# A change to a kernel

A Trainium2 kernel in Tile for eight cores. Each change is traced through the code before it is run; then its result is given, and at the end why.

## The inputs

From the reference program:

~~~python
kernel_name = 'mk_adj_preln_d4_adj_r2_6e7de7'
~~~

The reference program's inputs, by name, type and shape, before any split over the cores:

~~~text
x: bfloat16 [1354, 256]
adj: bfloat16 [1354, 1354]
L0_gnn_t: bfloat16 [1]
L0_gnn_weight: bfloat16 [256, 256]
L1_gnn_W1: bfloat16 [256, 64]
L1_gnn_W2: bfloat16 [64, 64]
L1_gnn_W3: bfloat16 [256, 64]
L1_gnn_U1: bfloat16 [2, 256, 256]
L1_gnn_U2: bfloat16 [2, 256, 256]
L1_gnn_U3: bfloat16 [2, 256, 256]
L1_gnn_gamma: bfloat16 [256]
L1_gnn_beta: bfloat16 [256]
L2_gnn_Wq: bfloat16 [256, 2048]
L2_gnn_Wk: bfloat16 [256, 2048]
L2_gnn_Wv: bfloat16 [256, 2048]
L2_gnn_Wout: bfloat16 [2048, 256]
L3_gnn_W_sa: bfloat16 [256, 256]
L3_gnn_a_sa: bfloat16 [1, 512]
L3_gnn_W_gcnb: bfloat16 [256, 256]
L3_gnn_b_gcnb: bfloat16 [256]
L3_gnn_Wa: bfloat16 [1, 512]
L3_gnn_ba: bfloat16 [1]
L3_gnn_Wb: bfloat16 [1, 512]
L3_gnn_bb: bfloat16 [1]
~~~

## The kernel

This version passes the check below.

~~~python
from concourse import bass, mybir
BF = mybir.dt.bfloat16
F32 = mybir.dt.float32
I16 = mybir.dt.int16
A = mybir.AluOpType
ACT = mybir.ActivationFunctionType
AX = mybir.AxisListType
GROUPS = [list(range(8))]
N, D, H, W, B = 1354, 256, 88, 176, 11
NS = 8 * W
PADQ, PADV = 72, 16
MID = 2.0 ** -6
PARTS = [(0, 60), (60, 60), (120, 56)]
STARTS = [168 * c + (c + 1) // 4 for c in range(8)]
def input_shard_spec():
    return {}
def kernel(tc, ins, outs):
    nc = tc.nc
    pid = nc.partition_id()
    row0 = pid * 168 + (pid + 1) // 4
    off = pid * 10 - ((pid + 1) // 4) * 8
    V, S, G = nc.vector, nc.scalar, nc.gpsimd
    def order(i, after, cls="NoSync"):
        tc.add_manual_dep(i.ins, after.ins.name, mybir.DependencyInfo(getattr(mybir.DependencyClass, cls), mybir.DependencyReason.DATA), reason="placement")
    class T:
        last = None
        @classmethod
        def keep(cls, i):
            if cls.last is not None:
                order(i, cls.last)
            cls.last = i
            return i
        @classmethod
        def matmul(cls, *a, **k):
            return cls.keep(nc.tensor.matmul(*a, **k))
        @classmethod
        def transpose(cls, *a, **k):
            return cls.keep(nc.tensor.transpose(*a, **k))
    stack = []
    def enter(cm):
        stack.append(cm)
        return cm.__enter__()
    def leave():
        stack.pop().__exit__(None, None, None)
    sb = enter(tc.sbuf_pool(name="sb", bufs=1))
    wk = enter(tc.sbuf_pool(name="wk", bufs=2))
    dr = enter(tc.tile_pool(name="dr", bufs=1, space=bass.MemoryType.DRAM))
    p1 = enter(tc.tile_pool(name="p1", bufs=1, reuse_waits="tile"))
    ps = enter(tc.psum_pool(name="psA", bufs=1))
    mbufs = 3
    def bank(dt=F32, tag="m", bufs=None):
        bufs = bufs or mbufs
        return ps.tile([128, 512 if dt == F32 else 1024], dt, name=tag + ("b" if dt == BF else ""), tag=tag, bufs=bufs)
    adj = ins["adj"]
    xo = sb.tile([H, 2, D], BF, name="xo")
    nc.sync.dma_start(out=xo[:], in_=ins["x"][bass.ds(row0, W), :].rearrange("(h p) d -> p h d", h=2))
    adjc = p1.tile([H, 2, N], BF, name="adjc")
    nc.sync.dma_start(out=adjc[:], in_=adj[bass.ds(row0, W), :].rearrange("(h p) c -> p h c", h=2))
    w0 = p1.tile([128, 2, D], BF, name="w0")
    nc.sync.dma_start(out=w0[:], in_=ins["L0_gnn_weight"].rearrange("(k p) c -> p k c", p=128))
    tsb = p1.tile([128, 1], BF, name="tsb")
    nc.sync.dma_start(out=tsb[:], in_=ins["L0_gnn_t"][:].partition_broadcast(128))
    w1 = p1.tile([128, 2, 64], BF, name="w1")
    w3 = p1.tile([128, 2, 64], BF, name="w3")
    w2 = p1.tile([64, 64], BF, name="w2")
    nc.sync.dma_start(out=w1[:], in_=ins["L1_gnn_W1"].rearrange("(k p) c -> p k c", p=128))
    nc.sync.dma_start(out=w3[:], in_=ins["L1_gnn_W3"].rearrange("(k p) c -> p k c", p=128))
    nc.sync.dma_start(out=w2[:], in_=ins["L1_gnn_W2"][:, :])
    bulk = []
    def load(dst, src):
        bulk.append(nc.sync.dma_start(out=dst, in_=src))
    us = [p1.tile([128, 2, 2, D], BF, name="u" + nm) for nm in ("U1", "U2", "U3")]
    gam = p1.tile([H, D], BF, name="gam")
    bet = p1.tile([H, D], BF, name="bet")
    acol = p1.tile([128, 11, W], BF, name="acol")
    wq = sb.tile([128, 2, 2048], BF, name="wq")
    wkk = sb.tile([128, 2, 2048], BF, name="wkk")
    wv = sb.tile([128, 2, 2048], BF, name="wv")
    wout = sb.tile([128, 16, D], BF, name="wout")
    adjf = sb.tile([128, 11, N], BF, name="adjf")
    wsa = sb.tile([128, 2, D], BF, name="wsa")
    asa = sb.tile([128, 2, 2], BF, name="asa")
    wg = sb.tile([128, 2, D + 2], BF, name="wg")
    wab2 = sb.tile([128, 2, 2], BF, name="wab2")
    bab = sb.tile([H, 2], BF, name="bab")
    bgb = sb.tile([H, D], BF, name="bgb")
    def bulk_loads():
        load(acol[:, 0:10, :], adj[0:1280, bass.ds(row0, W)].rearrange("(t p) c -> p t c", p=128))
        load(acol[0:74, 10, :], adj[1280:1354, bass.ds(row0, W)])
        for u, nm in zip(us, ("U1", "U2", "U3")):
            load(u[:], ins["L1_gnn_" + nm].rearrange("s (k p) c -> p s k c", p=128))
        load(adjf[:, 0:5, :], adj[0:640, :].rearrange("(t p) c -> p t c", p=128))
        load(adjf[:, 5:10, :], adj[640:1280, :].rearrange("(t p) c -> p t c", p=128))
        load(adjf[0:74, 10, :], adj[1280:1354, :])
        load(gam[:], ins["L1_gnn_gamma"][:].partition_broadcast(H))
        load(bet[:], ins["L1_gnn_beta"][:].partition_broadcast(H))
        load(wkk[:], ins["L2_gnn_Wk"].rearrange("(k p) c -> p k c", p=128))
        load(wq[:], ins["L2_gnn_Wq"].rearrange("(k p) c -> p k c", p=128))
        load(wv[:], ins["L2_gnn_Wv"].rearrange("(k p) c -> p k c", p=128))
        load(wout[:], ins["L2_gnn_Wout"].rearrange("(k p) c -> p k c", p=128))
        load(wsa[:], ins["L3_gnn_W_sa"].rearrange("(k p) c -> p k c", p=128))
        for lr in range(2):
            for k in range(2):
                load(asa[:, k, lr:lr + 1], ins["L3_gnn_a_sa"][0:1, 256 * lr + 128 * k:256 * lr + 128 * k + 128].rearrange("o p -> p o"))
        load(wg[:, :, 0:D], ins["L3_gnn_W_gcnb"].rearrange("(k p) c -> p k c", p=128))
        for j, nm in enumerate(("L3_gnn_Wa", "L3_gnn_Wb")):
            for k in range(2):
                load(wg[:, k, D + j:D + j + 1], ins[nm][0:1, 128 * k:128 * k + 128].rearrange("o p -> p o"))
                load(wab2[:, k, j:j + 1], ins[nm][0:1, 256 + 128 * k:256 + 128 * k + 128].rearrange("o p -> p o"))
        load(bab[:, 0:1], ins["L3_gnn_ba"][:].partition_broadcast(H))
        load(bab[:, 1:2], ins["L3_gnn_bb"][:].partition_broadcast(H))
        load(bgb[:], ins["L3_gnn_b_gcnb"][:].partition_broadcast(H))
    zero = sb.tile([128, 512], BF, name="zero")
    V.memset(zero[:], 0.0)
    half = sb.tile([128, 2], F32, name="half")
    V.memset(half[:], -0.5)
    idf = sb.tile([128, 128], F32, name="idf")
    V.memset(idf[:], 0.0)
    G.affine_select(out=idf[:], in_=idf[:], compare_op=A.not_equal, fill=1.0, base=0, pattern=[[-1, 128]], channel_multiplier=1)
    idb = sb.tile([128, 128], BF, name="idb")
    ones = sb.tile([128, 128], BF, name="ones")
    xall = [p1.tile([128, B, D + 2], BF, name=f"xall{s}") for s in range(2)]
    ktall = [p1.tile([67, NS], BF, name=f"ktall{s}") for s in range(2)]
    qt = [p1.tile([67, W], BF, name=f"qt{s}") for s in range(2)]
    ET = p1.tile([128, B, 188], BF, name="ET")
    idx = p1.tile([128, 2, 64], BF, name="idx")
    mk = [p1.tile([128, B, n + 4], BF, name=f"mk{g}") for g, (_, n) in enumerate(PARTS)]
    hml = p1.tile([H, 2, 3], BF, name="hml")
    bits = p1.tile([128, 11, 128], BF, name="bits")
    dgs = [p1.tile([128, 64], BF, name=f"dg{g}") for g in range(3)]
    offd = p1.tile([128, 68], BF, name="offd")
    def later_constants():
        def mset(ap, v):
            order(V.memset(ap, v), ln0)
        order(V.tensor_copy(idb[:], idf[:]), ln0)
        for s in range(2):
            mset(xall[s][:, :, D:D + 1], 1.0)
            mset(qt[s][64:67, :], 0.0)
            mset(qt[s][64:65, :], 1.0)
        mset(ones[:], 1.0)
        mset(offd[:], 0.0)
        mset(ET[:, :, W:], 0.0)
        for g in range(3):
            mset(dgs[g][:], 0.0)
        for j, gw in enumerate((60, 56)):
            order(V.tensor_copy(idx[:, j, :], idf[:, 0:64]), ln0)
            mset(idx[:, j, gw:64], 0.0)
        for g, (_, gw) in enumerate(PARTS):
            mset(mk[g][:, :, gw:gw + 4], 1.0)
        mset(hml[:], 1.0)
        for m in range(11):
            mset(bits[:, m, :], 2.0 ** (m - 1))
        V.tensor_scalar(offd[0:64, 0:64], idf[0:64, 0:64], 32768.0, -32768.0, op0=A.mult, op1=A.add)
    for s in range(2):
        G.memset(ktall[s][64:67, :], 1.0)
        G.memset(ktall[s][64:65, :], 0.0)
        for h, R0, n in ((1, 0, 2), (1, 3, 3)):
            c0 = 704 + H * R0 + 80
            G.memset(ktall[s][64:65, 704:NS].rearrange("p (r c) -> p r c", r=8)[:, R0:R0 + n, 80:H], -30000.0)
        for R in (2, 6):
            G.memset(ktall[s][64:65, 704 + H * R + 81:704 + H * R + H], -30000.0)
    def warm(n, cols=512):
        p = bank()
        for _ in range(n):
            T.matmul(p[:, 0:cols], lhsT=zero[:, 0:128], rhs=zero[:, 0:cols], start=True, stop=True)
    def broadcasts(*trip):
        with tc.collective(replica_groups=GROUPS, shared_outs=[t[0] for t in trip], sems=len(trip)) as cc:
            for sem, (dst, src, pat) in zip(cc.sems, trip):
                n = cc.remote_dma_broadcast_einops(dst, src, remote_sem=sem, repeat=pat, **({"sizes": {"b": B}} if "(a b)" in pat else {"sizes": {"h": 2}} if "(h c)" in pat else {}))
                cc.wait_inc(sem, n, acquire=[dst])
    def rows(dst, src):
        return [(dst[64 * h:64 * h + 64], src[:, h, :], "R (a b) d -> S (R a) b d") for h in range(2)]
    def stats(src):
        bs = wk.tile([H, 2, 6], F32, name="bs")
        mv = wk.tile([H, 2, 2], F32, name="mv")
        ve = wk.tile([H, 2], F32, name="ve")
        rs = wk.tile([H, 2], F32, name="rs")
        for h in range(2):
            V.bn_stats(out=bs[:, h, :], in_=src[:, h, :])
        for h in range(2):
            V.bn_aggr(out=mv[:, h, :], in_=bs[:, h, :])
        V.tensor_scalar(ve[:], mv[:, :, 1], 1e-5, None, op0=A.add)
        G.tensor_tensor(rs[:], ve[:], half[0:H, :], op=A.pow)
        return mv, rs
    def ln_relu(src, dst, f32=None):
        mv, rs = stats(src)
        c = wk.tile([H, 2, D], F32, name="lnt")
        for h in range(2):
            V.tensor_scalar(c[:, h, :], src[:, h, :], mv[:, h, 0:1], 0.0, op0=A.subtract, op1=A.max)
        t = f32[:] if f32 is not None else dst
        i = V.tensor_scalar(t[:, 0, :], c[:, 0, :], rs[:, 0:1], None, op0=A.mult)
        S.activation(t[:, 1, :], c[:, 1, :], ACT.Copy, scale=rs[:, 1:2])
        if f32 is not None:
            i = V.tensor_copy(dst[:, 0, :], t[:, 0, :])
            S.copy(dst[:, 1, :], t[:, 1, :])
        return i
    def transpose_rows(src, dst, dt=BF, idn=None, evac=None, p=None, p2=None):
        nk = dst.shape[1]
        p = p or bank(dt)
        pv = p[:, 0:nk * W].rearrange("p (k h r) -> p k h r", k=nk, h=2)
        for h in range(2):
            for k in range(nk):
                i = T.transpose(pv[:, k, h, :], src[:, h, 128 * k:128 * k + 128], (idn or idb)[0:H, 0:H])
        (evac or V.tensor_copy)(dst, p[:, 0:nk * W].rearrange("p (k r) -> p k r", k=nk))
    warm(14)
    h0 = p1.tile([H, 2, D], BF, name="h0")
    ln0 = ln_relu(xo, h0[:])
    xfball = p1.tile([128, B, 2 * D], BF, name="xfball")
    h0all = xfball[:].rearrange("p b d -> p (b d)")[:, 0:B * D].rearrange("p (b d) -> p b d", b=B)
    broadcasts(*rows(h0all, h0))
    later_constants()
    adjw = p1.tile([H, 2, 2, 8, H], BF, name="adjw")
    V.memset(adjw[:, :, 1, 0:7, 80:H], 0.0)
    for k in range(2):
        n = 80 if k else H
        V.tensor_copy(adjw[:, :, k, 0:3, 0:n], adjc[:, :, 0:504].rearrange("p h (r i) -> p h r i", r=3)[:, :, :, H * k:H * k + n])
        V.tensor_copy(adjw[:, :, k, 3:7, 0:n], adjc[:, :, 505:1177].rearrange("p h (r i) -> p h r i", r=4)[:, :, :, H * k:H * k + n])
        V.tensor_copy(adjw[:, :, k, 7, :], adjc[:, :, 1178 + H * k:1266 + H * k])
    V.tensor_copy(adjw[:, :, 1, 2, 80:81], adjc[:, :, 504:505])
    V.tensor_copy(adjw[:, :, 1, 6, 80:81], adjc[:, :, 1177:1178])
    adjT = sb.tile([128, B, W], BF, name="adjT")
    for g in range(3):
        nb = min(4, B - 4 * g)
        p = bank(BF)
        for q in range(nb):
            for h in range(2):
                T.transpose(p[:, W * q + H * h:W * q + H * h + H], adjw[:, h, :, :, :].rearrange("p k r i -> p (k r i)")[:, 4 * g + q::B], idb[0:H, 0:H])
        (S.copy if g == 1 else V.tensor_copy)(adjT[:, 4 * g:4 * g + nb, :].rearrange("p b r -> p (b r)"), p[:, 0:W * nb])
    tsf = p1.tile([128, 2], F32, name="tsf")
    V.tensor_copy(tsf[:, 0:1], tsb[:])
    V.tensor_scalar(tsf[:, 1:2], tsf[:, 0:1], -1.0, 1.0, op0=A.mult, op1=A.add)
    h0T = p1.tile([128, 2, W], BF, name="h0T")
    transpose_rows(h0, h0T[:], evac=lambda o, i: V.tensor_scalar(o, i, tsf[:, 1:2], None, op0=A.mult))
    w1T = p1.tile([64, 2, 128], BF, name="w1T")
    p = bank(BF)
    for k in range(2):
        T.transpose(p[0:64, 128 * k:128 * k + 128], w1[:, k, :], idb[:])
    S.copy(w1T[:].rearrange("p a b -> p (a b)"), p[0:64, 0:256])
    w12 = p1.tile([128, 2, 64], BF, name="w12")
    p = bank()
    for k in range(2):
        T.matmul(p[:, 64 * k:64 * k + 64], lhsT=w1T[:, k, :], rhs=w2[:], start=True, stop=True)
    S.copy(w12[:].rearrange("p a b -> p (a b)"), p[:, 0:128])
    warm(6)
    aggT = p1.tile([128, 2, W], BF, name="aggT")
    p = bank()
    for dch in range(2):
        for b in range(B):
            T.matmul(p[:, W * dch:W * dch + W], lhsT=h0all[:, b, 128 * dch:128 * dch + 128], rhs=adjT[:, b, :], start=b == 0, stop=b == B - 1)
    V.scalar_tensor_tensor(aggT[:], p[:, 0:2 * W].rearrange("p (k r) -> p k r", k=2), tsf[:, 0:1], h0T[:], op0=A.mult, op1=A.add)
    x1 = sb.tile([H, 2, D], F32, name="x1")
    p = bank()
    for h in range(2):
        for k in range(2):
            T.matmul(p[0:H, D * h:D * h + D], lhsT=aggT[:, k, H * h:H * h + H], rhs=w0[:, k, :], start=k == 0, stop=k == 1)
    V.tensor_tensor(x1[:].rearrange("p h d -> p (h d)"), p[0:H, :], xo[:].rearrange("p h d -> p (h d)"), op=A.add)
    warm(9)
    own = [p1.tile([H, 2, D], BF, name=f"xa{s}") for s in range(3)]
    ln_relu(x1, own[0][:])
    xfb = [p1.tile([H, 2, 2 * D], BF, name=f"xfb{s}") for s in range(2)]
    rfb = p1.tile([H, 2, 2], F32, name="rfb")
    zp = None
    Em = p1.tile([128, B, W], BF, name="Em")
    thr = [p1.tile([128, n], BF, name=f"thr{g}") for g, (_, n) in enumerate(PARTS)]
    first = None
    def z_terms(lhs, u, s, n0, nn):
        for h in range(2):
            for k in range(2):
                yield T.matmul(zp[h][0:H, 0:D], lhsT=lhs[:, k, H * h:H * h + H], rhs=u[:, s, k, :], start=n0 + k == 0, stop=n0 + k == nn - 1)
    mbs = p1.tile([128, 17, 677], BF, name="mbs")
    def piece(k):
        t, c0 = k // 2, 677 * (k % 2)
        n = min(128, N - 128 * t)
        return adjf[0:n, t, c0:c0 + 677], mbs[0:n, k - 5 if k > 4 else 0, :]
    def bias_mask(eng, k, after=None):
        src, m = piece(k)
        i = eng.tensor_scalar(m, src, 0.0, -262144.0, op0=A.is_equal, op1=A.mult)
        if after is not None:
            order(i, after, "Sync")
        return i
    def bias_add(k, after=None):
        src, m = piece(k)
        i = G.tensor_tensor(src, src, m, op=A.add)
        if after is not None:
            order(i, after, "Sync")
    gp = [None, None]
    product = None
    def start_product(s):
        nonlocal product
        src = xall[0] if s == 0 else xfball
        nd = D + 1 if s == 0 else 2 * D
        for h in range(2):
            gp[h] = bank(tag=f"q{h}", bufs=1)
        def gen():
            for h in range(2):
                for b in range(B):
                    T.matmul(gp[h][0:H, 0:nd], lhsT=adjT[:, b, H * h:H * h + H], rhs=src[:, b, 0:nd], start=b == 0, stop=b == B - 1)
                    yield
        product = gen()
    def beside(n):
        for _ in range(n):
            next(product, None)
    for s in range(2):
        xT = p1.tile([128, 2, W], BF, name=f"xT{s}")
        if s:
            beside(2)
        transpose_rows(own[s], xT[:])
        if s:
            beside(2)
        p = bank()
        for k in range(2):
            T.matmul(p[0:64, 0:W], lhsT=w3[:, k, :], rhs=xT[:, k, :], start=k == 0, stop=k == 1)
        kown = p1.tile([64, W], BF, name=f"kown{s}")
        kc = V.tensor_copy(kown[:], p[0:64, 0:W])
        if s:
            for k in range(13, 22):
                order(bias_mask(V, k), kc)
        broadcasts((ktall[s][0:64, :].rearrange("p (h r c) -> p h r c", h=2, r=8), kown[:], "R p (h c) -> S p h R c"), *rows(xall[s][:, :, 0:D], own[s]))
        p = bank()
        for k in range(2):
            T.matmul(p[0:64, 0:W], lhsT=w12[:, k, :], rhs=xT[:, k, :], start=k == 0, stop=k == 1)
        S.copy(qt[s][0:64, :], p[0:64, 0:W])
        nm3 = p1.tile([H, 2, 3], F32, name=f"nm3{s}")
        nmx = p1.tile([H, 2], F32, name=f"nmx{s}")
        p = None
        if s:
            beside(6)
        else:
            warm(4)
            start_product(0)
        for h in range(2):
            for c in range(3):
                c1 = min(NS, 512 * c + 512)
                L = bank()
                T.matmul(L[0:H, 0:c1 - 512 * c], lhsT=qt[s][:, H * h:H * h + H], rhs=ktall[s][:, 512 * c:c1], start=True, stop=True)
                r = V.tensor_reduce(nm3[:, h, c:c + 1], L[0:H, 0:c1 - 512 * c], axis=AX.X, op=A.max)
                first = first or r
                if 3 * h + c > 2:
                    beside(2 if s else 3)
            V.tensor_reduce(nmx[:, h:h + 1], nm3[:, h, :], axis=AX.X, op=A.max, negate=True)
            V.tensor_copy(hml[:, h, 1:2], nmx[:, h:h + 1])
            V.tensor_tensor(hml[:, h, 2:3], nmx[:, h:h + 1], hml[:, h, 1:2], op=A.subtract)
        beside(22)
        for h in range(2):
            p = bank(tag="q2", bufs=1)
            T.matmul(p[64:67, 0:H], lhsT=hml[:, h, :], rhs=idb[0:H, 0:H], start=True, stop=True)
            qrow = V.tensor_copy(qt[s][64:67, H * h:H * h + H], p[64:67, 0:H])
        if s == 0:
            bulk_loads()
            for i in bulk:
                tc.add_manual_dep(i.ins, first.ins.name, mybir.DependencyInfo(mybir.DependencyClass.Sync, mybir.DependencyReason.DATA), reason="bulk loads after the first gathers")
        dm = bank(tag="q2", bufs=1)
        for g in range(6):
            nb = min(2, B - 2 * g)
            p = bank()
            if g:
                T.matmul(dm[:, 0:256], lhsT=zero[:, 0:128], rhs=zero[:, 0:256], start=True, stop=True)
            for q in range(nb):
                T.matmul(p[:, W * q:W * q + W], lhsT=ktall[s][:, 2 * g + q::B], rhs=qt[s][:], start=True, stop=True)
            lastexp = S.activation(ET[:, 2 * g:2 * g + nb, 0:W], p[:, 0:W * nb].rearrange("p (b r) -> p b r", b=nb), ACT.Exp)
        goal = p1.tile([64, 3], F32, name=f"goal{s}")
        def total(g):
            gw = PARTS[g][1]
            seq("v", V.tensor_scalar(goal[0:gw, g:g + 1], fb[g][0:gw, gw:gw + 1], -0.9, None, op0=A.mult))
        n = D if s == 0 else 2 * D
        ys = []
        for h in range(2):
            y = wk.tile([H, 2 * D + 2], F32, name="y")
            i = V.tensor_tensor(y[:, 0:n], gp[h][0:H, 0:n], own[0][:, h, :] if s == 0 else xfb[0][:, h, :], op=A.add)
            order(i, qrow)
            if s == 0:
                order(V.tensor_copy(rfb[:, h, 0:1], gp[h][0:H, D:D + 1]), qrow)
            ys.append(y)
        def scaled(s=s, ys=ys, lastexp=lastexp):
            for h in range(2):
                for q in range(2):
                    i = G.tensor_scalar(xfb[s][:, h, D * q:D * q + D], ys[h][:, 0:D] if s == 0 else ys[h][:, D * q:D * q + D], rfb[:, h, q:q + 1], None, op0=A.mult)
                    order(i, lastexp)
        if s == 0:
            zp = [bank(tag=f"z{h}", bufs=1) for h in range(2)]
        else:
            scaled()
        dummy = bank()
        def u_products(s=s, xT=xT):
            if s:
                yield from z_terms(xT[:], us[2], 0, 4, 12)
            else:
                p = bank()
                for h in range(2):
                    for t in range(11):
                        kk = min(128, N - 128 * t)
                        T.matmul(p[0:H, 64 * h:64 * h + 64], lhsT=acol[0:kk, t, H * h:H * h + H], rhs=ones[0:kk, 0:64], start=t == 0, stop=t == 10)
                    yield 1
                V.tensor_copy(rfb[:, :, 1], p[0:H, 0:128:64])
                V.tensor_scalar(rfb[:], rfb[:], 1.0, 1e-12, op0=A.add, op1=A.max)
                V.reciprocal(rfb[:], rfb[:])
                scaled()
                broadcasts(*rows(xfball, xfb[0]))
                for _ in range(10):
                    yield None
            fT = p1.tile([128, 4, W], BF, name=f"fT{s}")
            p = bank(BF)
            pv = p[:, 0:4 * W].rearrange("p (k h r) -> p k h r", k=4, h=2)
            for h in range(2):
                for k in range(4):
                    T.transpose(pv[:, k, h, :], xfb[s][:, h, 128 * k:128 * k + 128], idb[0:H, 0:H])
                yield 1
                S.copy(fT[:, :, H * h:H * h + H], pv[:, :, h, :])
            for _ in range(3):
                yield None
            for q in range(2):
                yield from z_terms(fT[:, 2 * q:2 * q + 2, :], us[q], s, (6 if s else 0) + 2 * q, 12)
            while True:
                yield None
        products = u_products()
        chain = {}
        def seq(eng, i):
            if eng in chain:
                order(i, chain[eng])
            chain[eng] = i
            return i
        def above(g):
            g0, gw = PARTS[g]
            return seq("v", V.tensor_tensor(mk[g][:, :, 0:gw], ET[:, :, g0:g0 + gw], thr[g][:].unsqueeze(1).to_broadcast([128, B, gw]), op=A.is_gt))
        def mass(g):
            gw = PARTS[g][1]
            return fb[g][0:gw, 0:gw]
        def masses(g, b0, b1):
            g0, gw = PARTS[g]
            for b in range(b0, b1):
                T.matmul(fb[g][0:68, 0:gw + 2], lhsT=ET[:, b, g0:g0 + 68], rhs=mk[g][:, b, 0:gw + 2], start=False, stop=b == B - 1)
        def decide(g):
            gw = PARTS[g][1]
            return seq("a", S.activation(dgs[g][0:gw, 0:gw], mass(g), ACT.Sign, bias=goal[0:gw, g:g + 1]))
        def add_bit(g, m):
            gw = PARTS[g][1]
            T.matmul(fb[g][:, 256:256 + gw], lhsT=bits[:, m, :], rhs=dgs[g][:, 0:gw], start=True, stop=True)
        def update(g, m):
            gw = PARTS[g][1]
            ti = thr[g][:].bitcast(I16)
            seq("v", V.scalar_tensor_tensor(ti, fb[g][:, 256:256 + gw], (gw - 1) * 2.0 ** (m - 1) - (0 if m else 0.5), ti, op0=A.add, op1=A.add))
        for g in range(3):
            V.memset(thr[g][:], MID)
        fb = [bank(tag=f"q{g}", bufs=1) for g in range(3)]
        for g in range(3):
            above(g)
        steps = [(g, m) for m in range(10, -1, -1) for g in range(3)]
        for j in range(len(steps) + 1):
            prev = steps[j - 1] if j else None
            if j < len(steps):
                g, m = steps[j]
                T.matmul(fb[g][0:68, 0:PARTS[g][1] + 2], lhsT=offd[:], rhs=idx[:, g // 2, 0:PARTS[g][1] + 2], start=True, stop=False)
                masses(g, 0, B)
            if prev:
                add_bit(*prev)
            if j < 3:
                total(g)
            if prev:
                update(*prev)
            if j < len(steps):
                dec = decide(g)
            if next(products) is None:
                nd = 320 if m > 8 else 192
                T.matmul(dummy[:, 0:nd], lhsT=zero[:, 0:128], rhs=zero[:, 0:nd], start=True, stop=True)
            if prev:
                pg, pm = prev
                above(pg)
                if s == 0 and pg == 1 and pm % 2:
                    bias_mask(G, 4 - pm // 2, dec)
                    bias_add(4 - pm // 2)
                if s and pg == 1 and pm > 1:
                    for k in range(5 + 2 * (10 - pm), min(22, 7 + 2 * (10 - pm))):
                        bias_add(k, dec)
                if pm == 0:
                    g0, gw = PARTS[pg]
                    seq("v", V.tensor_tensor(Em[:, :, g0:g0 + gw], mk[pg][:, :, 0:gw], ET[:, :, g0:g0 + gw], op=A.mult))
        for _ in range(4):
            T.matmul(dummy[:, 384:512], lhsT=zero[:, 0:128], rhs=zero[:, 0:128], start=True, stop=True)
        if s == 0:
            for k in range(5, 13):
                seq("v", bias_mask(V, k))
        for h in range(2):
            p = bank()
            for b in range(B):
                T.matmul(p[0:H, 0:D + 1], lhsT=Em[:, b, H * h:H * h + H], rhs=xall[s][:, b, 0:D + 1], start=b == 0, stop=b == B - 1)
            if h and s == 0:
                start_product(1)
                beside(1)
            rc = wk.tile([H, 1], F32, name="rc")
            V.reciprocal(rc[:], p[0:H, D:D + 1])
            if h:
                lastact = S.activation(own[s + 1][:, h, :], p[0:H, 0:D], ACT.Copy, scale=rc[:])
            else:
                V.tensor_scalar(own[s + 1][:, h, :], p[0:H, 0:D], rc[:], None, op0=A.mult)
    aT = p1.tile([128, 2, W], BF, name="aT")
    transpose_rows(own[2], aT[:])
    list(z_terms(aT[:], us[2], 1, 10, 12))
    wsaT = sb.tile([128, 2, D], BF, name="wsaT")
    p = bank(BF)
    for ko in range(2):
        for kd in range(2):
            T.transpose(p[:, 256 * ko + 128 * kd:256 * ko + 128 * kd + 128], wsa[:, kd, 128 * ko:128 * ko + 128], idb[:])
    order(S.copy(wsaT[:].rearrange("p a b -> p (a b)"), p[:, 0:512]), lastact)
    warm(10)
    vecs = sb.tile([128, 2, 4], F32, name="vecs")
    p = bank()
    for kd in range(2):
        for ko in range(2):
            T.matmul(p[:, 2 * kd:2 * kd + 2], lhsT=wsaT[:, ko, 128 * kd:128 * kd + 128], rhs=asa[:, ko, :], start=ko == 0, stop=ko == 1)
    order(S.copy(vecs[:, :, 0:2], p[:, 0:4].rearrange("p (a b) -> p a b", a=2)), lastact)
    order(S.copy(vecs[:, :, 2:4], wab2[:]), lastact)
    warm(16)
    slrep = sb.tile([128, 2, 128], F32, name="slrep")
    onesf = sb.tile([128, 128], F32, name="onesf")
    G.memset(onesf[:], 1.0)
    for k in range(2):
        S.activation(slrep[:, k, :], onesf[:], ACT.Copy, scale=vecs[:, k, 0:1])
    y1 = p1.tile([H, 2, D], F32, name="y1")
    yg = p1.tile([H, 2, D], F32, name="yg")
    for h in range(2):
        V.tensor_tensor(y1[:, h, :], zp[h][0:H, 0:D], own[0][:, h, :], op=A.add)
    mv, rs = stats(y1)
    x2 = sb.tile([H, 2, D], F32, name="x2")
    xb = p1.tile([H, 2, D], F32, name="xb")
    order(G.tensor_tensor(xb[:], x1[:], bet[:].unsqueeze(1).to_broadcast([H, 2, D]), op=A.add), chain["v"], "Sync")
    for h in range(2):
        V.scalar_tensor_tensor(yg[:, h, :], y1[:, h, :], mv[:, h, 0:1], gam[:], op0=A.subtract, op1=A.mult)
    for h in range(2):
        V.scalar_tensor_tensor(x2[:, h, :], yg[:, h, :], rs[:, h:h + 1], xb[:, h, :], op0=A.mult, op1=A.add)
    leave()
    leave()
    p2 = enter(tc.tile_pool(name="p2", bufs=1, reuse_waits="tile"))
    ps = enter(tc.psum_pool(name="psB", bufs=1))
    mbufs = 8
    h2 = p2.tile([H, 2, D], BF, name="h2")
    ln_relu(x2, h2[:])
    h2T = p2.tile([128, 2, W], BF, name="h2T")
    transpose_rows(h2, h2T[:])
    qT = p2.tile([128, 2, 1496], BF, name="qT")
    kT = p2.tile([128, 2, 1496], BF, name="kT")
    vloc = p2.tile([H, 2, 2048], BF, name="vloc")
    def project(dst, w, sc):
        for j, (dch, c0) in enumerate((a, b) for a in range(2) for b in range(0, 8, 2)):
            p = bank()
            for ci in range(2):
                col = (c0 + ci) * 256 + 128 * dch
                for k in range(2):
                    T.matmul(p[:, W * ci:W * ci + W], lhsT=w[:, k, col:col + 128], rhs=h2T[:, k, :], start=k == 0, stop=k == 1)
            o = dst[:, dch, bass.ds(PADQ - off, NS)].rearrange("p (r c) -> p c r", c=8)[:, c0:c0 + 2, :]
            i = p[:, 0:2 * W].rearrange("p (c r) -> p c r", c=2)
            if j % 2:
                V.tensor_scalar(o, i, sc, None, op0=A.mult)
            else:
                S.activation(o, i, ACT.Copy, scale=sc)
    project(kT, wkk, 1.0)
    for h in range(2):
        for c in range(4):
            p = bank()
            for k in range(2):
                T.matmul(p[0:H, :], lhsT=h2T[:, k, H * h:H * h + H], rhs=wv[:, k, 512 * c:512 * c + 512], start=k == 0, stop=k == 1)
            (V.tensor_copy if c % 2 else S.copy)(vloc[:, h, 512 * c:512 * c + 512], p[0:H, :])
    project(qT, wq, 1.0 / 32)
    vd = dr.tile([PADV + NS + 64, D], BF, name="vd")
    nc.sync.dma_start(out=vd[PADV:PADV + NS, :].rearrange("(h p c) d -> p h (c d)", h=2, p=H), in_=vloc[:])
    vt = p2.tile([128, 11, D], BF, name="vt")
    nc.sync.dma_start(out=vt[:, 0:10, :], in_=vd[bass.ds(off + PADV, 1280), :].rearrange("(t p) d -> p t d", p=128))
    nc.sync.dma_start(out=vt[0:74, 10, :], in_=vd[bass.ds(off + PADV + 1280, 74), :])
    leave()
    ps = enter(tc.psum_pool(name="psC", bufs=1))
    a2a = p2.tile([128, 8, 2, W], BF, name="a2a")
    rmx = p2.tile([128, 11], F32, name="rmx")
    rsm = p2.tile([128, 11], F32, name="rsm")
    turn = {}
    def seq(eng, i):
        if eng in turn:
            order(i, turn[eng])
        turn[eng] = i
        return i
    def spin(n):
        o = ps.tile([128, 512], F32, name="Od", tag="O", bufs=2)
        for _ in range(n):
            T.matmul(o[:], lhsT=zero[:, 0:128], rhs=zero[:], start=True, stop=True)
    def av(t, n, AT):
        o = ps.tile([128, 2, 128], F32, name="O", tag="O", bufs=2)
        for dch in range(2):
            for k in range(11):
                kk = min(128, N - 128 * k)
                T.matmul(o[:, dch, 0:n], lhsT=vt[0:kk, k, 128 * dch:128 * dch + 128], rhs=AT[0:kk, k, 0:n], start=k == 0, stop=k == 10)
        return t, n, o
    def put(t, n, o):
        for c in range(8):
            lo, hi = max(STARTS[c], 128 * t), min(STARTS[c] + W, 128 * t + n)
            if lo < hi:
                i = seq("v", V.tensor_copy(a2a[:, c, :, lo - STARTS[c]:hi - STARTS[c]], o[:, :, lo - 128 * t:hi - 128 * t]))
        return i
    def qk(t):
        n = min(128, N - 128 * t)
        L = ps.tile([128, 1536], F32, name="LB", tag="L")
        for c0 in range(0, N, 512):
            c1 = min(N, c0 + 512)
            for k in range(2):
                T.matmul(L[0:n, c0:c1], lhsT=qT[:, k, PADQ + 128 * t:PADQ + 128 * t + n], rhs=kT[:, k, PADQ + c0:PADQ + c1], start=k == 0, stop=k == 1)
        return L
    es = {}
    def exps(t, L):
        n = min(128, N - 128 * t)
        lb = p2.tile([128, N], F32, name="lb", bufs=2)
        seq("v", V.tensor_tensor_reduce(lb[0:n, :], L[0:n, 0:N], adjf[0:n, t, :], 2.0, -3e38, op0=A.add, op1=A.max, accum_out=rmx[0:n, t:t + 1]))
        nm = wk.tile([128, 1], F32, name="nm")
        seq("v", V.tensor_scalar(nm[0:n, :], rmx[0:n, t:t + 1], -1.0, None, op0=A.mult))
        es[t] = p2.tile([128, N], BF, name="e", bufs=3)
        seq("a", S.activation(es[t][0:n, :], lb[0:n, :], ACT.Exp, bias=nm[0:n, :], scale=1.0, accum_out=rsm[0:n, t:t + 1]))
    def normalized(t):
        n = min(128, N - 128 * t)
        sc = wk.tile([128, 1], F32, name="sc")
        seq("v", V.reciprocal(sc[0:n, :], rsm[0:n, t:t + 1]))
        seq("v", V.scalar_tensor_tensor(sc[0:n, :], rmx[0:n, t:t + 1], -2e5, sc[0:n, :], op0=A.is_gt, op1=A.mult))
        en = p2.tile([128, N], BF, name="en", bufs=2)
        seq("v", V.tensor_scalar(en[0:n, :], es[t][0:n, :], sc[0:n, :], None, op0=A.mult))
        return en
    def transposed(t, en):
        n = min(128, N - 128 * t)
        AT = p2.tile([128, 11, 128], BF, name="AT", bufs=2)
        for g in range(2):
            nb = 7 if g == 0 else 4
            p = ps.tile([128, 1024], BF, name="tp", tag="T", bufs=3)
            for q in range(nb):
                k = 7 * g + q
                kk = min(128, N - 128 * k)
                T.transpose(p[0:kk, 128 * q:128 * q + n], en[0:n, 128 * k:128 * k + kk], idb[0:n, 0:n])
            pv = p[:].rearrange("p (t r) -> p t r", t=8)
            if g == 0:
                seq("a", S.copy(AT[:, 0:7, 0:n], pv[:, 0:7, 0:n]))
            else:
                seq("a", S.copy(AT[:, 7:10, 0:n], pv[:, 0:3, 0:n]))
                seq("a", S.copy(AT[0:74, 10, 0:n], pv[0:74, 3, 0:n]))
        return t, n, AT
    exps(0, qk(0))
    spin(6)
    exps(1, qk(1))
    spin(6)
    pend = evac = None
    for t in range(11):
        en = normalized(t)
        if evac:
            put(*evac)
            evac = None
        L = qk(t + 2) if t < 9 else None
        if t == 10:
            evac = av(*pend)
            pend = transposed(t, en)
            put(*evac)
            break
        now = transposed(t, en)
        if L is not None:
            exps(t + 2, L)
        if pend:
            evac = av(*pend)
        pend = now
    lastev = put(*av(*pend))
    leave()
    hall = p2.tile([128, 8, 2, W], BF, name="hall")
    with tc.collective(replica_groups=GROUPS, shared_outs=[hall[:]], sems=1) as cc:
        (recv,) = cc.sems
        n = cc.remote_dma_broadcast_einops(hall[:].rearrange("p s k r -> p s (k r)"), a2a[:].rearrange("p s k r -> p s (k r)"), remote_sem=recv, rearrange="R p S f -> S p R f")
        cc.wait_inc(recv, n, acquire=[hall[:]])
    ps = enter(tc.psum_pool(name="psD", bufs=1))
    mbufs = 8
    m01 = sb.tile([128, B, W], BF, name="m01")
    order(V.tensor_scalar(m01[:], adjT[:], 0.0, None, op0=A.not_equal), lastev)
    warm(9)
    x3 = sb.tile([H, 2, D], F32, name="x3")
    for h in range(2):
        p = bank()
        for k in range(16):
            T.matmul(p[0:H, 0:D], lhsT=hall[:, k // 2, k % 2, H * h:H * h + H], rhs=wout[:, k, :], start=k == 0, stop=k == 15)
        V.tensor_tensor(x3[:, h, :], p[0:H, 0:D], x2[:, h, :], op=A.add)
    leave()
    leave()
    p3 = enter(tc.tile_pool(name="p3", bufs=1, reuse_waits="tile"))
    ps = enter(tc.psum_pool(name="psE", bufs=1))
    warm(9)
    h3f = p3.tile([H, 2, D], F32, name="h3f")
    g3w = p3.tile([H, 2, D // 2 + 1], F32, name="g3w")
    g3 = g3w[:].bitcast(BF)
    ln_relu(x3, g3[:, :, 0:D], f32=h3f)
    h3T = p3.tile([128, 2, W], F32, name="h3T")
    transpose_rows(h3f, h3T[:], dt=F32, idn=idf)
    own4 = p3.tile([H, 2, 4], F32, name="own4")
    p = bank()
    for h in range(2):
        for k in range(2):
            T.matmul(p[0:H, 4 * h:4 * h + 4], lhsT=h3T[:, k, H * h:H * h + H], rhs=vecs[:, k, :], start=k == 0, stop=k == 1)
    V.tensor_copy(g3w[:, :, D // 2:], p[0:H, 0:8].rearrange("p (a b) -> p a b", a=2)[:, :, 1:2])
    V.tensor_copy(own4[:], p[0:H, 0:8].rearrange("p (a b) -> p a b", a=2))
    g3wall = p3.tile([128, B, D // 2 + 1], F32, name="g3wall")
    g3all = g3wall[:].bitcast(BF)
    broadcasts(*rows(g3wall, g3w))
    slB = p3.tile([128, W], F32, name="slB")
    p = bank()
    for k in range(2):
        T.matmul(p[:, 0:W], lhsT=slrep[:, k, :], rhs=h3T[:, k, :], start=k == 0, stop=k == 1)
    S.copy(slB[:], p[:, 0:W])
    warm(10)
    xh = p3.tile([H, 2, D], F32, name="xh")
    G.tensor_scalar(xh[:], x3[:], 0.5, None, op0=A.add)
    bsum = p3.tile([H, 2, 2], F32, name="bsum")
    V.tensor_tensor(bsum[:], own4[:, :, 2:4], bab[:].unsqueeze(1).to_broadcast([H, 2, 2]), op=A.add)
    pj = bank()
    for dch in range(2):
        for b in range(B):
            T.matmul(pj[:, W * dch:W * dch + W], lhsT=g3all[:, b, 128 * dch:128 * dch + 128], rhs=adjT[:, b, :], start=b == 0, stop=b == B - 1)
    jT = p3.tile([128, 2, W], BF, name="jT")
    S.copy(jT[:], pj[:, 0:2 * W].rearrange("p (k r) -> p k r", k=2))
    ea = p3.tile([128, B, W], BF, name="ea")
    scr = p3.tile([128, B, W], F32, name="scr")
    eb = p3.tile([128, B, W], BF, name="eb")
    spans = ((0, 4), (4, 8), (8, 11))
    for b in range(8, 11):
        S.activation(scr[:, b, :], slB[:], ACT.Identity, bias=g3wall[:, b, D // 2:D // 2 + 1])
    for b0, b1 in spans:
        nb = b1 - b0
        sc_ = scr[:, b0:b1, :]
        if b0 < 8:
            V.tensor_tensor(sc_, slB[:].unsqueeze(1).to_broadcast([128, nb, W]), g3wall[:, b0:b1, D // 2].unsqueeze(2).to_broadcast([128, nb, W]), op=A.add)
        V.scalar_tensor_tensor(sc_, sc_, 0.01, sc_, op0=A.mult, op1=A.max)
        S.activation(eb[:, b0:b1, :], sc_, ACT.Exp, scale=-1.0)
    for b0, b1 in spans:
        V.tensor_tensor(ea[:, b0:b1, :], eb[:, b0:b1, :], m01[:, b0:b1, :], op=A.mult)
    pbs = []
    for h in range(2):
        pb = bank()
        for k in range(2):
            T.matmul(pb[0:H, 0:D + 2], lhsT=jT[:, k, H * h:H * h + H], rhs=wg[:, k, :], start=k == 0, stop=k == 1)
        pbs.append(pb)
    pe = [bank(), bank()]
    pes = bank()
    for i, (b0, b1) in enumerate(spans):
        if i:
            warm(2)
        for b in range(b0, b1):
            for dch in range(2):
                T.matmul(pe[dch][:, 0:W], lhsT=g3all[:, b, 128 * dch:128 * dch + 128], rhs=ea[:, b, :], start=b == 0, stop=b == B - 1)
    for h in range(2):
        for b in range(B):
            T.matmul(pes[0:H, 64 * h:64 * h + 64], lhsT=ea[:, b, H * h:H * h + H], rhs=ones[:, 0:64], start=b == 0, stop=b == B - 1)
    zbs, ats = [], []
    for h in range(2):
        at = p3.tile([H, 2], F32, name=f"at{h}")
        V.tensor_tensor(at[:], pbs[h][0:H, D:D + 2], bsum[:, h, :], op=A.add)
        S.activation(at[:], at[:], ACT.Tanh, scale=0.5)
        V.tensor_scalar(at[:], at[:], 0.5, 0.5, op0=A.mult, op1=A.add)
        zb = p3.tile([H, D], F32, name=f"zb{h}")
        V.tensor_tensor(zb[:], pbs[h][0:H, 0:D], bgb[:], op=A.add)
        S.activation(zb[:], zb[:], ACT.Copy, scale=at[:, 1:2])
        zbs.append(zb)
        ats.append(at)
    eT = p3.tile([128, 2, W], BF, name="eT")
    V.tensor_copy(eT[:, 0, :], pe[0][:, 0:W])
    S.copy(eT[:, 1, :], pe[1][:, 0:W])
    esr = p3.tile([H, 2], F32, name="esr")
    V.tensor_scalar(esr[:], pes[0:H, 0:128:64], 1e-5, None, op0=A.add)
    V.reciprocal(esr[:], esr[:])
    ob = p3.tile([H, 2, D], BF, name="ob")
    for h in range(2):
        V.tensor_tensor(ats[h][:, 0:1], ats[h][:, 0:1], esr[:, h:h + 1], op=A.mult)
    for h in range(2):
        pa = bank()
        for k in range(2):
            T.matmul(pa[0:H, 0:D], lhsT=eT[:, k, H * h:H * h + H], rhs=wsa[:, k, :], start=k == 0, stop=k == 1)
        V.scalar_tensor_tensor(zbs[h][:], pa[0:H, 0:D], ats[h][:, 0:1], zbs[h][:], op0=A.mult, op1=A.add)
        S.activation(zbs[h][:], zbs[h][:], ACT.Tanh, scale=0.5)
        V.scalar_tensor_tensor(ob[:, h, :], zbs[h][:], 0.5, xh[:, h, :], op0=A.mult, op1=A.add)
    oall = p3.tile([H, 2, 8, D], BF, name="oall")
    broadcasts(*[(oall[:, h], ob[:, h, :], "R p d -> S p R d") for h in range(2)])
    leave()
    out = outs[0]
    for h in range(2):
        n = 80 if h else H
        eng = (nc.sync, nc.scalar)
        for k, (R0, R1) in enumerate(((0, 3), (3, 7))):
            o = out[STARTS[R0]:STARTS[R0] + 168 * (R1 - R0), :].rearrange("(r i) d -> i r d", r=R1 - R0)
            eng[k].dma_start(out=o[H * h:H * h + n], in_=oall[0:n, h, R0:R1, :])
        eng[h].dma_start(out=out[1178 + H * h:1266 + H * h, :], in_=oall[:, h, 7, :])
    nc.sync.dma_start(out=out[504:505, :], in_=oall[80:81, 1, 2, :])
    nc.scalar.dma_start(out=out[1177:1178, :], in_=oall[80:81, 1, 6, :])
    while stack:
        leave()
~~~

## The check

Each version is built for the chip and then run in the instruction-level simulator with its race detector on. The run must end, and the outputs must be finite and agree with the reference within bounds. A version can fail by a data race, a semaphore race, a deadlock, NaN or inf, wrong values, a read of memory that it has not written, or a refusal by the build. The simulator fills memory that was never written with NaN and refuses most reads of bytes that still belong to an earlier tile. Tile gives a tile its slot at its first write; tiles of one tag take their slots in the order in which the code first writes them, while other ready work may be reordered; a deadlock over slots is found when the kernel is built. The race detector takes semaphore waits and drains, with what follows from them, as order. Queue order serves between TensorE's matmuls and transposes, except in the row-tile case below; on another engine it does not order a compute instruction's write after an earlier compute instruction's read, whatever the distance. It also counts as data races, when nothing orders them, two engines on one PSUM bank and 32-partition quadrant, reads included; two matmuls from different row tiles of one tiling mode into one bank and quadrant; and two Pool instructions in which different Q7 cores both read or both write the same 16 partitions, the cores being counted from each operand's start partition. A wait on an engine's compute instruction covers its earlier compute instructions. Most reads of SBUF or PSUM bytes last written under another tensor's name are refused, padding included.

## Change 1, to the kernel above

~~~diff
--- before.py
+++ after.py
@@ -122,10 +122,10 @@
     xall = [p1.tile([128, B, D + 2], BF, name=f"xall{s}") for s in range(2)]
     ktall = [p1.tile([67, NS], BF, name=f"ktall{s}") for s in range(2)]
     qt = [p1.tile([67, W], BF, name=f"qt{s}") for s in range(2)]
-    ET = p1.tile([128, B, 188], BF, name="ET")
+    ET = [p1.tile([128, B, 68], BF, name=f"ET{g}") for g in range(3)]
     idx = p1.tile([128, 2, 64], BF, name="idx")
     mk = [p1.tile([128, B, n + 4], BF, name=f"mk{g}") for g, (_, n) in enumerate(PARTS)]
-    hml = p1.tile([H, 2, 3], BF, name="hml")
+    hml = p1.tile([H, 2, 67], BF, name="hml")
     bits = p1.tile([128, 11, 128], BF, name="bits")
     dgs = [p1.tile([128, 64], BF, name=f"dg{g}") for g in range(3)]
     offd = p1.tile([128, 68], BF, name="offd")
@@ -139,7 +139,8 @@
             mset(qt[s][64:65, :], 1.0)
         mset(ones[:], 1.0)
         mset(offd[:], 0.0)
-        mset(ET[:, :, W:], 0.0)
+        for g, (_, gw) in enumerate(PARTS):
+            mset(ET[g][:, :, gw:], 0.0)
         for g in range(3):
             mset(dgs[g][:], 0.0)
         for j, gw in enumerate((60, 56)):
@@ -147,7 +148,8 @@
             mset(idx[:, j, gw:64], 0.0)
         for g, (_, gw) in enumerate(PARTS):
             mset(mk[g][:, :, gw:gw + 4], 1.0)
-        mset(hml[:], 1.0)
+        mset(hml[:, :, 0:64], 0.0)
+        mset(hml[:, :, 64:67], 1.0)
         for m in range(11):
             mset(bits[:, m, :], 2.0 ** (m - 1))
         V.tensor_scalar(offd[0:64, 0:64], idf[0:64, 0:64], 32768.0, -32768.0, op0=A.mult, op1=A.add)
@@ -294,7 +296,10 @@
         def gen():
             for h in range(2):
                 for b in range(B):
-                    T.matmul(gp[h][0:H, 0:nd], lhsT=adjT[:, b, H * h:H * h + H], rhs=src[:, b, 0:nd], start=b == 0, stop=b == B - 1)
+                    T.matmul(gp[h][0:H, 0:nd], lhsT=adjT[:, b, H * h:H * h + H], rhs=src[:, b, 0:nd], start=b == 0, stop=s == 0 and b == B - 1)
+                    yield
+                if s:
+                    T.matmul(gp[h][0:H, 0:nd], lhsT=idb[0:H, 0:H], rhs=xfb[0][:, h, :], start=False, stop=True)
                     yield
         product = gen()
     def beside(n):
@@ -322,64 +327,78 @@
         S.copy(qt[s][0:64, :], p[0:64, 0:W])
         nm3 = p1.tile([H, 2, 3], F32, name=f"nm3{s}")
         nmx = p1.tile([H, 2], F32, name=f"nmx{s}")
-        p = None
+        chain = {}
+        def seq(eng, i):
+            if eng in chain:
+                order(i, chain[eng])
+            chain[eng] = i
+            return i
+        for g in range(3):
+            V.memset(thr[g][:], MID)
         if s:
             beside(6)
         else:
             warm(4)
             start_product(0)
+        def negmax(h):
+            seq("v", V.tensor_reduce(nmx[:, h:h + 1], nm3[:, h, :], axis=AX.X, op=A.max, negate=True))
+            seq("v", V.tensor_copy(hml[:, h, 65:66], nmx[:, h:h + 1]))
+            return seq("v", V.tensor_tensor(hml[:, h, 66:67], nmx[:, h:h + 1], hml[:, h, 65:66], op=A.subtract))
+        def maxrow(h):
+            p = bank(tag="q2", bufs=1)
+            T.matmul(p[0:67, 0:H], lhsT=hml[:, h, :], rhs=idb[0:H, 0:H], start=True, stop=True)
+            seq("v", V.tensor_copy(qt[s][64:67, H * h:H * h + H], p[64:67, 0:H]))
+        def exps(g):
+            g0, gw = PARTS[g]
+            for b0, b1 in ((0, 8), (8, B)):
+                p = bank()
+                for b in range(b0, b1):
+                    T.matmul(p[:, gw * (b - b0):gw * (b - b0) + gw], lhsT=ktall[s][:, b::B], rhs=qt[s][:, g0:g0 + gw], start=True, stop=True)
+                seq("a", S.activation(ET[g][:, b0:b1, 0:gw], p[:, 0:gw * (b1 - b0)].rearrange("p (b r) -> p b r", r=gw), ACT.Exp))
+        n = D + 1 if s == 0 else 2 * D
+        ys = []
+        def take(h):
+            if s == 0:
+                y = wk.tile([H, D + 2], F32, name="y")
+                seq("a", S.copy(y[:, 0:n], gp[h][0:H, 0:n]))
+                ys.append(y)
+            else:
+                for q in range(2):
+                    seq("a", S.activation(xfb[s][:, h, D * q:D * q + D], gp[h][0:H, D * q:D * q + D], ACT.Copy, scale=rfb[:, h, q:q + 1]))
         for h in range(2):
             for c in range(3):
                 c1 = min(NS, 512 * c + 512)
                 L = bank()
                 T.matmul(L[0:H, 0:c1 - 512 * c], lhsT=qt[s][:, H * h:H * h + H], rhs=ktall[s][:, 512 * c:c1], start=True, stop=True)
-                r = V.tensor_reduce(nm3[:, h, c:c + 1], L[0:H, 0:c1 - 512 * c], axis=AX.X, op=A.max)
+                r = seq("v", V.tensor_reduce(nm3[:, h, c:c + 1], L[0:H, 0:c1 - 512 * c], axis=AX.X, op=A.max))
                 first = first or r
-                if 3 * h + c > 2:
+                if h:
                     beside(2 if s else 3)
-            V.tensor_reduce(nmx[:, h:h + 1], nm3[:, h, :], axis=AX.X, op=A.max, negate=True)
-            V.tensor_copy(hml[:, h, 1:2], nmx[:, h:h + 1])
-            V.tensor_tensor(hml[:, h, 2:3], nmx[:, h:h + 1], hml[:, h, 1:2], op=A.subtract)
-        beside(22)
-        for h in range(2):
-            p = bank(tag="q2", bufs=1)
-            T.matmul(p[64:67, 0:H], lhsT=hml[:, h, :], rhs=idb[0:H, 0:H], start=True, stop=True)
-            qrow = V.tensor_copy(qt[s][64:67, H * h:H * h + H], p[64:67, 0:H])
+                if h and not c:
+                    maxrow(0)
+            if h == 0:
+                negmax(0)
+        beside(2)
+        take(0)
+        exps(0)
+        negmax(1)
+        beside(24)
+        take(1)
         if s == 0:
             bulk_loads()
             for i in bulk:
                 tc.add_manual_dep(i.ins, first.ins.name, mybir.DependencyInfo(mybir.DependencyClass.Sync, mybir.DependencyReason.DATA), reason="bulk loads after the first gathers")
-        dm = bank(tag="q2", bufs=1)
-        for g in range(6):
-            nb = min(2, B - 2 * g)
-            p = bank()
-            if g:
-                T.matmul(dm[:, 0:256], lhsT=zero[:, 0:128], rhs=zero[:, 0:256], start=True, stop=True)
-            for q in range(nb):
-                T.matmul(p[:, W * q:W * q + W], lhsT=ktall[s][:, 2 * g + q::B], rhs=qt[s][:], start=True, stop=True)
-            lastexp = S.activation(ET[:, 2 * g:2 * g + nb, 0:W], p[:, 0:W * nb].rearrange("p (b r) -> p b r", b=nb), ACT.Exp)
         goal = p1.tile([64, 3], F32, name=f"goal{s}")
         def total(g):
             gw = PARTS[g][1]
             seq("v", V.tensor_scalar(goal[0:gw, g:g + 1], fb[g][0:gw, gw:gw + 1], -0.9, None, op0=A.mult))
-        n = D if s == 0 else 2 * D
-        ys = []
-        for h in range(2):
-            y = wk.tile([H, 2 * D + 2], F32, name="y")
-            i = V.tensor_tensor(y[:, 0:n], gp[h][0:H, 0:n], own[0][:, h, :] if s == 0 else xfb[0][:, h, :], op=A.add)
-            order(i, qrow)
-            if s == 0:
-                order(V.tensor_copy(rfb[:, h, 0:1], gp[h][0:H, D:D + 1]), qrow)
-            ys.append(y)
-        def scaled(s=s, ys=ys, lastexp=lastexp):
+        def scaled(s=s, ys=ys):
             for h in range(2):
+                V.scalar_tensor_tensor(ys[h][:, 0:D], own[0][:, h, :], 1.0, ys[h][:, 0:D], op0=A.mult, op1=A.add)
                 for q in range(2):
-                    i = G.tensor_scalar(xfb[s][:, h, D * q:D * q + D], ys[h][:, 0:D] if s == 0 else ys[h][:, D * q:D * q + D], rfb[:, h, q:q + 1], None, op0=A.mult)
-                    order(i, lastexp)
+                    G.tensor_scalar(xfb[s][:, h, D * q:D * q + D], ys[h][:, 0:D], rfb[:, h, q:q + 1], None, op0=A.mult)
         if s == 0:
             zp = [bank(tag=f"z{h}", bufs=1) for h in range(2)]
-        else:
-            scaled()
         dummy = bank()
         def u_products(s=s, xT=xT):
             if s:
@@ -392,6 +411,8 @@
                         T.matmul(p[0:H, 64 * h:64 * h + 64], lhsT=acol[0:kk, t, H * h:H * h + H], rhs=ones[0:kk, 0:64], start=t == 0, stop=t == 10)
                     yield 1
                 V.tensor_copy(rfb[:, :, 1], p[0:H, 0:128:64])
+                for h in range(2):
+                    V.tensor_copy(rfb[:, h, 0:1], ys[h][:, D:D + 1])
                 V.tensor_scalar(rfb[:], rfb[:], 1.0, 1e-12, op0=A.add, op1=A.max)
                 V.reciprocal(rfb[:], rfb[:])
                 scaled()
@@ -413,22 +434,16 @@
             while True:
                 yield None
         products = u_products()
-        chain = {}
-        def seq(eng, i):
-            if eng in chain:
-                order(i, chain[eng])
-            chain[eng] = i
-            return i
         def above(g):
             g0, gw = PARTS[g]
-            return seq("v", V.tensor_tensor(mk[g][:, :, 0:gw], ET[:, :, g0:g0 + gw], thr[g][:].unsqueeze(1).to_broadcast([128, B, gw]), op=A.is_gt))
+            return seq("v", V.tensor_tensor(mk[g][:, :, 0:gw], ET[g][:, :, 0:gw], thr[g][:].unsqueeze(1).to_broadcast([128, B, gw]), op=A.is_gt))
         def mass(g):
             gw = PARTS[g][1]
             return fb[g][0:gw, 0:gw]
         def masses(g, b0, b1):
             g0, gw = PARTS[g]
             for b in range(b0, b1):
-                T.matmul(fb[g][0:68, 0:gw + 2], lhsT=ET[:, b, g0:g0 + 68], rhs=mk[g][:, b, 0:gw + 2], start=False, stop=b == B - 1)
+                T.matmul(fb[g][0:68, 0:gw + 2], lhsT=ET[g][:, b, :], rhs=mk[g][:, b, 0:gw + 2], start=False, stop=b == B - 1)
         def decide(g):
             gw = PARTS[g][1]
             return seq("a", S.activation(dgs[g][0:gw, 0:gw], mass(g), ACT.Sign, bias=goal[0:gw, g:g + 1]))
@@ -439,14 +454,11 @@
             gw = PARTS[g][1]
             ti = thr[g][:].bitcast(I16)
             seq("v", V.scalar_tensor_tensor(ti, fb[g][:, 256:256 + gw], (gw - 1) * 2.0 ** (m - 1) - (0 if m else 0.5), ti, op0=A.add, op1=A.add))
-        for g in range(3):
-            V.memset(thr[g][:], MID)
-        fb = [bank(tag=f"q{g}", bufs=1) for g in range(3)]
-        for g in range(3):
-            above(g)
+        fb = [bank(tag=f"q{g}", bufs=1) for g in range(2)]
+        above(0)
         steps = [(g, m) for m in range(10, -1, -1) for g in range(3)]
         for j in range(len(steps) + 1):
-            prev = steps[j - 1] if j else None
+            prev = steps[j - 1] if j > 1 else None
             if j < len(steps):
                 g, m = steps[j]
                 T.matmul(fb[g][0:68, 0:PARTS[g][1] + 2], lhsT=offd[:], rhs=idx[:, g // 2, 0:PARTS[g][1] + 2], start=True, stop=False)
@@ -459,6 +471,17 @@
                 update(*prev)
             if j < len(steps):
                 dec = decide(g)
+            if j == 0:
+                maxrow(1)
+                fb.append(bank(tag="q2", bufs=1))
+                exps(1)
+                add_bit(0, 10)
+                exps(2)
+                update(0, 10)
+                above(0)
+                above(1)
+            if j == 1:
+                above(2)
             if next(products) is None:
                 nd = 320 if m > 8 else 192
                 T.matmul(dummy[:, 0:nd], lhsT=zero[:, 0:128], rhs=zero[:, 0:nd], start=True, stop=True)
@@ -473,7 +496,7 @@
                         bias_add(k, dec)
                 if pm == 0:
                     g0, gw = PARTS[pg]
-                    seq("v", V.tensor_tensor(Em[:, :, g0:g0 + gw], mk[pg][:, :, 0:gw], ET[:, :, g0:g0 + gw], op=A.mult))
+                    seq("v", V.tensor_tensor(Em[:, :, g0:g0 + gw], mk[pg][:, :, 0:gw], ET[pg][:, :, 0:gw], op=A.mult))
         for _ in range(4):
             T.matmul(dummy[:, 384:512], lhsT=zero[:, 0:128], rhs=zero[:, 0:128], start=True, stop=True)
         if s == 0:
~~~

### Trace

1. Hunks in order.
   - ET becomes three tiles `ET{g}` of [128, 11, 68]. `hml` grows from 3 to 67 columns.
   - `later_constants`: pads `ET[g][:, :, gw:]` are zeroed. `hml` gets 0.0 in 0:64 and 1.0 in 64:67.
   - `gen()` gains an identity matmul of `xfb[0]` into `gp[h]` for s = 1 (tags q0, q1), with `stop` moved.
   - `chain`/`seq` and the `thr` memsets move up. New helpers are `negmax`, `maxrow` (q2), `exps` (m) and `take` (q0/q1 into `y` or `xfb[1]`).
   - The row-maximum loop is re-cut. The old exp loop, `dm`, `qrow` and `lastexp` go.
   - `scaled` adds `own[0]` on Vector. `rfb[:, h, 0:1]` now comes from `ys[h][:, D:D+1]`.
   - `above`, `masses` and `Em` index `ET[g]`.
   - The search takes two banks first. At j = 0 it runs maxrow(1), the q2 bank, exps(1), exps(2) and the update of (0, 10). At j = 1 it runs above(2). `prev` begins at j > 1.

2. ET shapes. `exps(g)` writes `ET[g][:, b0:b1, 0:gw]` for (0,8) and (8,11), so all 11 blocks are covered. The pad is 60:68 for g = 0, 1 and 56:68 for g = 2, and `mset(ET[g][:, :, gw:], 0.0)` writes it. `masses` loads `ET[g][:, b, :]`, 68 columns onto 68 output rows, all written. Formerly rows gw to 67 held neighbouring columns; now they hold zeros. `decide` and `total` read only rows 0:gw, so no value moves. `Em` reads 0:gw and lands at g0:g0+gw, covering 0..176.

3. `maxrow`. Does a 67-row product give the same three rows? `lhsT=hml[:, h, :]` is 88 × 67, and row 64 + i of the output is column 64 + i of `hml`. Column 64 is 1, while 65 and 66 are written by `negmax` as high part and remainder. The copy reads `p[64:67]` into `qt[s][64:67]`, the same pairing with `ktall` rows 64 (mask), 65 and 66 (ones). Rows 0:64 of the product are zeros nobody reads. For h = 1 the operand starts 134 bytes on, a multiple of 2, which meets the element alignment rule. Closed.

4. Does an early maxrow(0) spoil the second half's logits? It writes `qt[s][64:67, 0:88]`, while the h = 1 logits read `qt[s][:, 88:176]`, whose rows 64:67 are still (1, 0, 0). The h = 0 logits were issued before it. exps(0) needs columns 0:60, inside half 0. exps(1) needs 60:120 and exps(2) 120:176, and both follow maxrow(1) at j = 0. Closed by that placement.

5. Exp bank widths. 8 × 60 = 480 and 3 × 60 = 180; for g = 2, 448 and 168. All are under 512 fp32. Every matmul there uses `start=True` on its own columns and nothing accumulates, so clearing the bank's bits is harmless.

6. Is `gp[0]` complete when `take(0)` reads it? For s = 0 the h = 1 trips issue 3 + 3 + 3 = 9, then `beside(2)` makes 11, exactly the 11 blocks of h = 0. `beside(24)` finishes the other 11. For s = 1 each half is 12. Before `take(0)` come 1 + 2 + 2 + 6 + 6 + 2 = 19, so half 0 is done, and `beside(24)` covers the remaining 5.

7. The identity term. `lhsT=idb[0:H, 0:H]`, `rhs=xfb[0][:, h, :]` is 88 × 512 bf16, and the output is one full bank. It has `start=False` after a `start=True` at b = 0. Does something clear the bits between? q0 and q1 receive nothing else until `fb`, so it accumulates. The sum equals the old `gp + xfb[0]`, then scaled by `rfb`. The `s` tested is the parameter of `start_product`, 1 when called at the end of the first pass. K = 88 and K = 128 both exceed 64, so no small row tile arises.

8. `take` operands. `S.activation(xfb[1]..., gp..., scale=rfb[:, h, q:q+1])` has a PSUM input and a per-partition fp32 SBUF scale, legal for ScalarE. `rfb` was finished by the reciprocal in pass 0. For s = 0, `y` is [88, 258] and columns 0:257 are written. Column 256 is the row sum from the ones column of `xall[0]`. Both `y` tiles fit the two slots, and no later `y` is made in pass 1.

9. `scaled`, s = 0 only now. Vector adds `own[0]` to `ys[h][:, 0:256]`, in place with equal start partitions, then Pool multiplies by `rfb`. Column 256 was copied before and is not in the range rewritten. The result is (product + own) × reciprocal, as before. For s = 1 its call is removed and `take` fills both q halves of `xfb[1]` before the `fT` transposes. Pool reading Vector's output is a tile dependency, given a semaphore. The removed `order(i, lastexp)` only placed work.

10. Search trips. j = 0: masses(0), total(0), decide(0), then maxrow(1), add_bit(0, 10), update(0, 10), above(0), above(1). j = 1: `prev` is None; masses(1) uses `mk[1]` from above(1), then decide(1) and above(2). j = 2: masses(2), and `prev` is (1, 10). j = 3: masses(0) for m = 9 uses the `mk[0]` renewed at j = 0, and `prev` is (2, 10). j = 33: `prev` is (2, 0). Each of the 33 decisions is applied once. The side work at pg = 1 starts at j = 2 as before, so no bias piece is skipped.

11. Does add_bit clear a mass still needed? Its `start=True` clears bits but not data. Total and decide of the same g are traced first, and the next mass begins with its own `start=True`. Same-bank accesses of two engines within a tile are serialized.

12. Slots and cycles. Tag q2 runs maxrow(0), maxrow(1), `fb[2]` (first written j = 2). q0 and q1 run gp, then fb, after `take` has read. In pass 0 tag m runs the four exp banks of j = 0, then the degree bank at j = 0, then `dummy` at j = 2. Three slots suffice, since only `dummy` and one other bank live long. Every `seq` edge, PE edge and slot release points backward in the code: maxrow(1)'s PE step needs negmax(1), earlier in the Vector chain, and decide(0) needs total(0), earlier too. No cycle forms.

13. Races from moved writes. At s = 1 the `thr` memset comes after the last readers of pass 0, and exps(0) rewrites `ET[0]` after `Em` read it. These are WAR pairs on tiles, tracked from access history. `negmax(1)` writes `hml[:, 1, 65:67]` while maxrow(0) reads `hml[:, 0, :]`, disjoint bytes. A NoSync chain edge on a RAW pair such as copy then subtract does not replace the dependency; the update-then-above pair on `thr` already stands under such edges.

14. Names. `lastexp`, `qrow` and `dm` have no remaining reader. `exps` and `seq` are rebound later, after their last use here. `ys` inside the generator is read at j = 2 of pass 0, before rebinding. Space: ET +352 B, hml +256 B, `y` −2048 B, so the total shrinks.

15. Weighing. No fault was found. The riskiest new access is `take(0)` reading `gp[0]` in pass 0, where the count is exactly 11, closed by `beside(2)` after nine steps. Next is exps(1), which straddles both halves, closed by `maxrow(1)` before it. The forecast is a pass, the residual risk being an unseen builder check or schedule.

Verdict before the run: it passes the check (chance of passing: 87 in 100).

### Result

The version passed the check.

## Why change 1 passed

A near version read memory that it had not written, or went out of bounds:

~~~text
concourse.bass_interp.WorkerFailure: Worker process crashed during simulation: 1 (exit code 1), 2 (exit code 1), 3 (exit code 1), 4 (exit code 1), 5 (exit code 1), 6 (exit code 1), 7 (exit code 1), 8 (exit code 1)
Worker 1 raised RuntimeError: Attempt to read data for sbuf tensor ET_163 (id: 41) accessed memory that's partially uninitialized
(The other workers' errors are in this exception's `raised`, and on stderr.)
~~~

From that version to this one (the hunks that bear on the fault; 2 others are left out):

~~~diff
--- before.py
+++ after.py
@@ -123,5 +123,5 @@
     ktall = [p1.tile([67, NS], BF, name=f"ktall{s}") for s in range(2)]
     qt = [p1.tile([67, W], BF, name=f"qt{s}") for s in range(2)]
-    ET = p1.tile([128, B, 188], BF, name="ET")
+    ET = [p1.tile([128, B, 68], BF, name=f"ET{g}") for g in range(3)]
     idx = p1.tile([128, 2, 64], BF, name="idx")
     mk = [p1.tile([128, B, n + 4], BF, name=f"mk{g}") for g, (_, n) in enumerate(PARTS)]
@@ -140,5 +140,6 @@
         mset(ones[:], 1.0)
         mset(offd[:], 0.0)
-        mset(ET[:, :, W:], 0.0)
+        for g, (_, gw) in enumerate(PARTS):
+            mset(ET[g][:, :, gw:], 0.0)
         for g in range(3):
             mset(dgs[g][:], 0.0)
@@ -354,5 +355,5 @@
                 for b in range(b0, b1):
                     T.matmul(p[:, gw * (b - b0):gw * (b - b0) + gw], lhsT=ktall[s][:, b::B], rhs=qt[s][:, g0:g0 + gw], start=True, stop=True)
-                seq("a", S.activation(ET[:, b0:b1, g0:g0 + gw], p[:, 0:gw * (b1 - b0)].rearrange("p (b r) -> p b r", r=gw), ACT.Exp))
+                seq("a", S.activation(ET[g][:, b0:b1, 0:gw], p[:, 0:gw * (b1 - b0)].rearrange("p (b r) -> p b r", r=gw), ACT.Exp))
         n = D + 1 if s == 0 else 2 * D
         ys = []
@@ -443,5 +444,5 @@
             g0, gw = PARTS[g]
             for b in range(b0, b1):
-                T.matmul(fb[g][0:68, 0:gw + 2], lhsT=ET[:, b, g0:g0 + 68], rhs=mk[g][:, b, 0:gw + 2], start=False, stop=b == B - 1)
+                T.matmul(fb[g][0:68, 0:gw + 2], lhsT=ET[g][:, b, :], rhs=mk[g][:, b, 0:gw + 2], start=False, stop=b == B - 1)
         def decide(g):
             gw = PARTS[g][1]
~~~

The place most easily broken is the mass product of part 0 at j = 0. It loads 68 weight columns per block, while part 0 has only 60 rows of exponentials. With one shared `ET`, `lhsT=ET[:, b, g0:g0 + 68]` for g = 0 reads columns 0 to 67. At that moment in pass 0 only `exps(0)` has run, filling 0:60, and the `mset` had filled only 176:188. Columns 60 to 67 belong to `exps(1)`, which the new order issues after `masses(0, ...)`. The near version stops with "accessed memory that's partially uninitialized" on tensor `ET_163`. The message names the tensor but not the instruction. By the code only this matmul can be the reader: `above(0)` reads columns 0:60 alone, and every later mass product follows `exps(1)` and `exps(2)`.

In the passing version each part has its own `[128, B, 68]` tile. `mset(ET[g][:, :, gw:], 0.0)` writes 60:68 for parts 0 and 1 and 56:68 for part 2, and `exps(g)` writes 0:gw in all 11 blocks. So `lhsT=ET[g][:, b, :]` meets only written bytes, whichever parts are still to come. Before this change the six-group loop filled all 176 columns before the first mass product, which protected the wide read. The rule, that most reads of unwritten bytes are refused, comes from the check and the message.

On a chip. No chip run of this version is shown, and a pass in the simulator leaves that open.

The trace in hindsight. Step 2 decided it: it counted the pad and the 68-column load and found all of them written. It did not say that the new order, with `exps(1)` after the first mass product, is what makes the split matter; it spoke only of values ("Formerly rows gw to 67 held neighbouring columns").

That sentence is also false for part 2: its rows 56 to 67 came from columns 176:188 of the old `ET`, which the `mset` had already zeroed. Only parts 0 and 1 held neighbouring columns there, so the conclusion that no value moves stands.

Step 12's two counts hold. For j below 3, `steps[j]` is (j, 10), so `fb[2]` is first written at j = 2. In pass 0 the generator yields 1, 1 and then None, so the first dummy product is at j = 2 as well.

The pass settles step 15's residual doubt about the build and schedule for the simulator.

To carry over. When a producer loop is split so that a consumer starts after only part of it, compare the full width of each consumer read, padding columns included, with what has been written by then.
